# A change to a kernel

A Trainium2 kernel in raw Bass. Each change is traced through the code before it is run; then its result is given, and at the end why.

## The inputs

The reference program's inputs, by name, type and shape:

~~~text
L0_attn_x: float32 [4, 1024, 128]
L0_attn_w_q: float32 [128, 128]
L0_attn_w_k: float32 [128, 128]
L0_attn_w_v: float32 [128, 128]
L0_ffn_wg: float32 [128, 8]
L0_ffn_W: float32 [8, 128, 128]
L0_ffn_b: float32 [8, 128]
L1_attn_Wu: float32 [128, 128]
L1_attn_bu: float32 [128]
L1_attn_Wv: float32 [128, 128]
L1_attn_bv: float32 [128]
L1_attn_W1: float32 [64, 64]
L1_attn_b1: float32 [64]
L1_attn_W2: float32 [64, 64]
L1_attn_b2: float32 [64]
L1_attn_W3: float32 [64, 128]
L1_attn_b3: float32 [128]
L1_attn_Wo: float32 [128, 128]
L1_attn_bo: float32 [128]
L1_ffn_Wg: float32 [128, 8]
L1_ffn_W1: float32 [8, 128, 256]
L1_ffn_b1: float32 [8, 256]
L1_ffn_W2: float32 [8, 256, 128]
L1_ffn_b2: float32 [8, 128]
~~~

## The kernel

This version passes the check below. Parts that the changes do not touch are left out, as marked.

~~~python
from contextlib import ExitStack
import numpy as np
import concourse.bass as bass
from concourse import mybir
F32 = mybir.dt.float32
BF16 = mybir.dt.bfloat16
I32 = mybir.dt.int32
ALU = mybir.AluOpType
ACT = mybir.ActivationFunctionType
X = mybir.AxisListType.X
P = 128
D = 128
B, L = 4, 1024
T = B * L
NT = T // P
J = L // P
E = 8
CAP = T // E
H1 = 256
ROWW = D + 1
SLOTS0 = E * CAP
TILES0 = SLOTS0 // P
UNROLL = 8
HT = NT // 2
# ... lines 25 to 27 left out
FAR = 65536.0
FO = 64
KS = (0, 4, 2, 10, 1, 9, 5, 13)
NC = len(KS)
NFFT = 2 * L
RC = float(np.sqrt(0.5))
TC = float(np.cos(np.pi / 8))
TAU = float(np.tan(np.pi / 8))
HALF = 2
W = (B // HALF) * D
VGW = D + E
SCALE = float(D) ** -0.5
CONST = {}
# ... lines 41 to 48 left out
NCONST = _const_columns()
# ... lines 50 to 72 left out
    iv[0, 1, 0] = (-1.0) ** t
    iv[0, 2, 64:] = 2 * np.cos(th8).T
    iv[0, 3, 64:] = 2 * np.sin(th8).T
    iv[0] /= NFFT
    lay = lambda m: np.ascontiguousarray(m.transpose(2, 0, 1, 3).reshape(P, -1), np.float32)
    return lay(fw), lay(iv)
def rope_tables():
    theta = np.float32(10000.0 ** (-2.0 * (np.arange(D // 2) - 1.0) / D))
    ang = np.arange(L, dtype=np.float32)[:, None] * theta.astype(np.float32)[None, :]
    ang = ang.astype(np.float64)
    co = np.repeat(np.cos(ang), 2, axis=1).T
    si = np.repeat(np.sin(ang), 2, axis=1).T * np.where(np.arange(D) % 2, -1.0, 1.0)[:, None]
    return np.ascontiguousarray(np.stack([co, si], 1).reshape(P, -1), np.float32)
def position_table():
    pos = np.arange(L, dtype=np.float32)[:, None]
    div = np.exp(np.arange(0, FO, 2, dtype=np.float32) * np.float32(-(np.log(np.float32(10000.0)) / np.float32(FO))),
                 dtype=np.float64).astype(np.float32)
    ang = (pos * div.astype(np.float32)).astype(np.float32).astype(np.float64)
    pe = np.zeros((L, FO), np.float32)
    pe[:, 0::2] = np.sin(ang)
    pe[:, 1::2] = np.cos(ang)
    return np.ascontiguousarray(pe.T)
def constants():
    c = np.zeros((P, NCONST), np.float32)
    p = np.arange(P)
    put = lambda name, v: c.__setitem__((slice(None), slice(*CONST[name])), np.broadcast_to(v, (P, CONST[name][1] - CONST[name][0])))
    put("ident", np.eye(P))
    put("before", (p[:, None] < p[None, :]))
    put("mask", np.where(p[None, :] > p[:, None], -1e38, 0.0))
    e = np.arange(E)
    put("rank", E - e)
    put("e_cap", e * CAP)
    put("carry", np.tile(np.arange(NT) > 0, E))
    put("carry_half", np.tile(np.arange(HT) > 0, E))
    t = np.arange(L, dtype=np.float32).reshape(J, P).T
    put("decay", 0.5 * np.exp(np.float32(-0.01) * t))
    put("minus_half", -0.5)
    put("tile_no", np.arange(TILES1H))
    token = np.arange(T).reshape(NT, P).T
    c = c.view(np.int32)
    for name, v in (("token", token), ("token2", 2 * token), ("token2b", 2 * token + 1)):
        c[:, slice(*CONST[name])] = v
    return c.view(np.float32)
R0_REL, R0_OH, R0_CUM = 2, 6, 11
R1_AT, R1_STEPS = 15, 30
R1_REL, R1_M2, R1_OH, R1_CUM = 2, 7, 12, 18
def routing_step(h, step):
    return R1_AT + R1_STEPS * h + step
RAD_F = 22
N_L1W = E + 4
FILT_RADIX_AT, FILT_DFT_AT = 3, 6
SPLIT_AT = 9
GATES_AT = (24, 25, 29)
NORM_AT = {23: [(0, 0), (0, 1)], 24: [(1, 0), (1, 1)], 27: [(2, 0)], 28: [(2, 1)]}
COUNTS_AT = 27
PARTS = (slice(0, 96), slice(32, 64), slice(64, 96), slice(64, 96))
MOE0_FROM = 8
GROUP = CAP // P
ADD_BEFORE_MAX = {22: (4, 8), 23: (12, 16), 25: (20, 24), 29: (24, 28), 31: (28, 30)}
ADD_BEHIND_ROW = {21: (0, 4), 22: (8, 12), 24: (16, 20)}
ROUTING_BEFORE_MAX = {26: 6, 28: 8}
ROUTING_BEHIND_ROW = {26: 6, 27: 10, 28: R1_STEPS}
W_RING = 6
RING_PAIRS = W_RING // 2
W_COLS = H1 + 2 + 3 * D
B1_AT, W2_AT, B2_AT = H1, H1 + 2, H1 + 2 + 2 * D
PAIRS1 = TILES1 // 2
RING = (16, 15)
LAYER_TURNS = 16 * TILES0 // RING[0]
def turn(l, n):
    return 16 * (n // RING[l] + 1) + l * LAYER_TURNS
def projections_at(n):
    at = {1: [(0, 1)]}
    for b in range(1, B):
        at[J * b - 4] = [(b, 0)]
        at[J * b - 2] = [(b, 1)]
    return at.get(n, [])
def gates_at(n):
    return n in GATES_AT
def expert0_at(n):
    return [n - MOE0_FROM] if 0 <= n - MOE0_FROM < E else []
BV_AT, BU_AT, BO_AT = 0, D, 2 * D
NBIAS = 3 * D
PRELUDE = -3
VU_ORDER = (0, 1, 2, 3, 8, 9, 10, 11, 4, 5, 12, 13, 6, 7, 14, 15)
FORWARD_AT, INVERSE_AT, BACK_AT = (None, 4), (0, 8), (14, 21)
RADIX_FIRST = 10
RADIX_AT = {0: 6, 1: 6, 2: 5, 3: 5, 4: 1, 5: 1, 6: 1, 7: 1}
RADIX_AT.update({r: 5 if r in (8, 9, 10, 14, 15, 16) else 4 for r in range(8, 21)})
SUM_AT, SUM_PIECES = 26, 4
SCATTER_IN_PRELUDE, SCATTER_PIECES = 12, 2
NORM_IN_SCATTER = (4, 12)
FIRST_INV_MATS = {3: (0, 1), 5: (2, 3), 14: (4, 5, 6, 7)}
INV_MATS_AFTER, FW_MATS_AFTER = 24, 16
BACK_A_AFTER = 58
ISSUES_APART = 2
ISSUES_APART_IN_ROUNDS = 2
def conv_at(r):
    if r == PRELUDE:
        vu = [("vu", k) for k in range(len(VU_ORDER))]
        return (vu[:5] + [("t", 2 * B - 2), ("t", 2 * B - 1)] + vu[5:8] + [("g", B - 1)] + vu[8:12] + [("rc", 2)] + vu[12:]
                + [("fw", c) for c in range(NC)])
    if FORWARD_AT[1] <= r < FORWARD_AT[1] + NC // 2:
        return [("fw", NC + 2 * (r - FORWARD_AT[1]) + u) for u in range(2)]
    for h in range(HALF):
        at = INVERSE_AT[h]
        if at <= r < at + NC // 2:
            return [("inv", NC * h + 2 * (r - at) + u) for u in range(2)]
        k = r - BACK_AT[h]
        if 0 <= k <= 4:
            return ([("yt", 4 * h + k)] if k < 4 else []) + ([("wo", 4 * h + k - 1)] if k else [])
    return []
def two_layer_kernel(nc, x_in, cst_in, rope_in, fw_in, iv_in, pe_in, wqk_in, wvg_in, w0_in, b0_in,
                     fsmall_in, wv_in, wu_in, wg1_in, bvuo_in, wo_in,
                      w12_in, out):
    ctx = ExitStack()
    with ctx:
        def sb(name, shape, dt=F32):
            return ctx.enter_context(nc.sbuf_tensor(name, shape, dt))
        def ps(name, shape):
            return ctx.enter_context(nc.psum_tensor(name, shape, F32))
        def sem(name):
            return ctx.enter_context(nc.semaphore(name))
        slots0 = nc.dram_tensor("slots0", (SLOTS0, ROWW), F32, kind="Internal").ap()
        slots1 = nc.dram_tensor("slots1", (SLOTS1, ROWW), F32, kind="Internal").ap()
        moe0 = nc.dram_tensor("moe0", (T, D), F32, kind="Internal").ap()
        moe1 = nc.dram_tensor("moe1", (2 * T, D), F32, kind="Internal").ap()
        xres = sb("xres", [P, NT, D])
        row = sb("row", [P, NT, ROWW])
        xT = sb("xT", [P, T])
        cst = sb("cst", [P, NCONST])
        identb = sb("identb", [P, P], BF16)
        beforeb = sb("beforeb", [P, P], BF16)
        maskb = sb("maskb", [P, P], BF16)
        onesb = sb("onesb", [P, P], BF16)
        w0 = sb("w0", [P, E, D])
        bias = sb("bias", [P, NBIAS])
        biasb = sb("biasb", [P, NBIAS], BF16)
        pickb = sb("pickb", [P, P], BF16)
        w12 = sb("w12", [P, E, W_COLS])
        ring = sb("ring", [P, W_RING * W_COLS])
        wv = sb("wv", [P, D])
        wu = sb("wu", [P, D])
        wg1 = sb("wg1", [P, E])
# ... lines 217 to 254 left out
        WORK = 17408
        work = sb("work", [P, WORK])
        place = [0]
        def part(n, shape=None, **kw):
            a = work[:, place[0]:place[0] + n]
            place[0] += n
            assert place[0] <= WORK
            return a.rearrange(shape, **kw) if shape else a
# ... lines 263 to 302 left out
        S = [ps(f"psS{n}", [P, 2, 512]) for n in range(2)]
        TP = [ps(f"psT{n}", [P, 512]) for n in range(2)]
        O = [ps(f"psO{n}", [P, 512]) for n in range(2)]
        SB = [S[0][:, 0, :], S[0][:, 1, :], S[1][:, 0, :], S[1][:, 1, :]]
        def col(name, shape=None, **kw):
            a = cst[:, CONST[name][0]:CONST[name][1]]
            return a.rearrange(shape, **kw) if shape else a
        def table(k, half=None):
            a = tables[:, k, :, :].rearrange("p e i -> p (e i)")
            return (a if half is None else a[:, 0:E * HT]).rearrange("p (e i) -> p e i", e=E)
        def logits(half=None):
            a = lg[:, :, :].rearrange("p e i -> p (e i)")
            return (a if half is None else a[:, E * HT * half:E * HT * (half + 1)]).rearrange("p (e i) -> p e i", e=E)
        def one_hots(half=None):
            a = ohb[:, :, :].rearrange("p e i -> p (e i)")
            return a if half is None else a[:, 0:E * HT]
        REL, SCORE, EXPL, OH1, OH2, CUM = range(6)
        def ei(a):
            return a[:, :, :].rearrange("p e i -> p i e")
        def flat(a):
            return a[:, :, :].rearrange("p e i -> p (e i)")
        def over_e(a, n=NT):
            return a[:, 0:n].unsqueeze(1).to_broadcast([P, E, n])
        def over_i(name, n=NT):
            return col(name).unsqueeze(2).to_broadcast([P, E, n])
# ... lines 328 to 374 left out
        rope_done = sem("rope_done")
        s_full = sem("s_full")
        max_done = sem("max_done")
        exp_done = sem("exp_done")
        bias_done = sem("bias_done")
        pt_full = sem("pt_full")
        pt_act = sem("pt_act")
        pt_dve = sem("pt_dve")
        o_full = sem("o_full")
        rrec_done = sem("rrec_done")
        o_done = sem("o_done")
        xs_loaded = [sem(f"xs_loaded{m}") for m in range(RING[0])]
        sent_back = [sem(f"sent_back{m}") for m in range(RING[0])]
        e_t = [sem(f"e_t{l}") for l in range(2)]
        e_xT = [sem(f"e_xT{l}") for l in range(2)]
        e_y = [sem(f"e_y{l}") for l in range(2)]
        e_ys = [sem(f"e_ys{l}") for l in range(2)]
        e_w = sem("e_w")
        e_h = sem("e_h")
        e_ha = sem("e_ha")
        y0_loaded = [sem(f"y0_loaded{g}") for g in range(B)]
        y0_used = sem("y0_used")
        uvg_full = sem("uvg_full")
        uv_taken = sem("uv_taken")
        g_full = sem("g_full")
        lg1_done = sem("lg1_done")
        slot1_ready = sem("slot1_ready")
        expert_ready = sem("expert_ready")
        sent1 = [sem(f"sent1_{n}") for n in range(3)]
        ids2_done = sem("ids2_done")
        rad = sem("rad")
        x_full = sem("x_full")
        pmul = sem("pmul")
        x_free = sem("x_free")
        y_ready = sem("y_ready")
        b_full = sem("b_full")
        b_free = sem("b_free")
        conv_done = sem("conv_done")
        yt_full = sem("yt_full")
        yt_free = sem("yt_free")
        wo_full = sem("wo_full")
        wo_done = sem("wo_done")
        back_a_loaded = [sem(f"back_a_loaded{b}") for b in range(2)]
        back_loaded = [sem(f"back_loaded{n}") for n in range(NT // 8)]
        gated2 = sem("gated2")
        sums_a = sem("sums_a")
        out_a = sem("out_a")
        out_ready = sem("out_ready")
        stored = sem("stored")
        issued = sem("issued")
        T_USES, O_USES = [], []
        for n in range(NT):
            T_USES += [("p", n, c) for c in range((n % J + 4) // 4)]
            if n == FILT_RADIX_AT - 1:
                T_USES += [("h", 0), ("h", 1)]
            if n in (FILT_DFT_AT, FILT_DFT_AT + 1):
                T_USES += [("f", 2 * (n - FILT_DFT_AT) + u) for u in range(2)]
            if n:
                O_USES.append(("o", n - 1))
            T_USES += [("x", e) for e in expert0_at(n)]
            O_USES += [("y", e) for e in expert0_at(n - 1)]
            if gates_at(n):
                g = GATES_AT.index(n)
                T_USES += [("t", 2 * g), ("t", 2 * g + 1)]
                O_USES.append(("g", g))
            if n == COUNTS_AT:
                O_USES.append(("c", 1))
        O_USES.append(("o", NT - 1))
        T_AT = {use: u for u, use in enumerate(T_USES)}
        O_AT = {use: u for u, use in enumerate(O_USES)}
        SECOND = [n for n in range(NT) if n % J >= 4]
        def t_bank(*use):
            return TP[T_AT[use] % 2]
        def o_bank(*use):
            return O[O_AT[use] % 2]
        def pt_full_at(n, c):
            return sum(use[0] == "p" for use in T_USES[:T_AT[("p", n, c)] + 1])
        def wait_emptied(eng, uses, u):
            if u < 2:
                return
            kind, n, *c = uses[u - 2]
            if kind == "p":
                eng.wait_ge(*((pt_dve, SECOND.index(n) + 1) if c[0] else (pt_act, n + 1)))
            elif kind == "c":
                eng.wait_ge(rt, routing_step(n - 1, R1_CUM))
            else:
                if kind == "t":
                    n += 2 * B
                if kind == "h":
                    n = 4 * n + 3
                eng.wait_ge({"h": filt_v_done, "x": e_xT[0], "f": fs_free, "t": tr_free, "g": lg1_done, "o": o_done, "y": e_ys[0]}[kind], n + 1)
        C_USES = [use for r in range(PRELUDE, PAIRS1) for use in conv_at(r)]
        C_AT = {use: u for u, use in enumerate(C_USES)}
        def c_bank(*use):
            return SB[C_AT[use] % 4]
        def wait_c_emptied(eng, *use):
            if C_AT[use] < 4:
                return
            kind, n = C_USES[C_AT[use] - 4]
            if kind == "rc":
                eng.wait_ge(rt, routing_step(n - 1, R1_CUM))
            else:
                done = {"vu": uv_taken, "t": tr_free, "g": lg1_done, "fw": x_free, "inv": b_free, "yt": yt_free, "wo": wo_done}
                eng.wait_ge(done[kind], n + 1 + (2 * B if kind == "t" else 0))
        S_USES = [("pr", 0), ("pr", 1), ("s", 0)]
        for n in range(NT):
            for b, h in projections_at(n):
                S_USES += [("pr", 4 * b + 2 * h + u) for u in range(2)]
            if n + 1 < NT:
                S_USES.append(("s", n + 1))
        LAST_S, seen = {}, {}
        for use in S_USES:
            slot = use[1] % 2 if use[0] == "s" else (use[1] + 1) % 2
            LAST_S[use] = seen.get(slot)
            seen[slot] = use
        def wait_sent_back(eng, l, n):
            eng.wait_ge(sent_back[n % RING[l]], turn(l, n))
        def radix_forward(eng, steps, count, v, a, pm_, ej_, uv_):
            tt, stt = eng.tensor_tensor, eng.scalar_tensor_tensor
            def did(ins):
                ins.then_inc(steps, 1)
                count[0] += 1
                return count[0]
            def after(step):
                eng.wait_ge(steps, step)
# ... lines 500 to 571 left out
            def fill_slots(l, dst, n):
                for i in range(0, n, 8):
                    sp.dma_start(dst[i * P:(i + 8) * P, :].rearrange("(i p) w -> p i w", p=P),
                                 xs[:, :, :]).then_inc(slots_filled[l], 16)
# ... lines 576 to 580 left out
            def load_rows(l, src, n):
                m = n % RING[l]
                if n >= RING[l]:
                    wait_sent_back(sp, l, n - RING[l])
                sp.dma_start(row_slots[l][m], src[n * P:(n + 1) * P, :]).then_inc(xs_loaded[m], 16)
# ... lines 586 to 601 left out
            def wait_sent1(h):
                for s, n in zip(sent1, (HT // 2, HT // 2, HT)):
                    sp.wait_ge(s, 16 * n * (h + 1))
            def load_mats(c, src):
                sp.dma_start(mats[:, c, :, :], src[:, c * 4 * P:(c + 1) * 4 * P]).then_inc(mats_loaded[c], 16)
            def inverse_mats(h, c):
                sp.wait_ge(x_full, NC * h + c + 1)
                load_mats(c, iv_in)
# ... lines 610 to 643 left out
        def _(pool):
# ... lines 645 to 650 left out
            pool.tensor_copy(ids, col("token").bitcast(I32)).then_inc(ids_done, 1)
            def inverse_std(k, a=0, n=J):
                g = slice(J * (k % B) + a, J * (k % B) + a + n)
                pool.wait_ge(aggr_done, J * k + a + n)
                pool.tensor_scalar(veps[:, g], mv[:, g, 1], 1e-5, None, ALU.add).then_inc(veps_done, n)
                pool.wait_ge(veps_done, J * k + a + n)
                pool.tensor_tensor(rstd[:, g], veps[:, g], col("minus_half")[:, 0:n], ALU.pow).then_inc(rstd_done, n)
            n_issued = [0]
            def after_issue(apart=ISSUES_APART):
                n_issued[0] += 1
                if n_issued[0] % apart == 0:
                    pool.wait_ge(issued, n_issued[0])
            def dispatch(h, k, i):
                i += HT * h
                pool.indirect_dma_start(slots1[:, :], bass.IndirectOffsetOnAxis(ap=(slot1, slot2)[k][:, i:i + 1], axis=0),
                                        row[:, i, :], None, bounds_check=SLOTS1 - 1, oob_is_err=False,
                                        engine_sem=issued).then_inc(sent1[2 if k else i % HT // 8], 16)
                after_issue(ISSUES_APART_IN_ROUNDS if h else ISSUES_APART)
            def second_ids(h, g):
                at = slice(HT * h + 8 * g, HT * h + 8 * g + 8)
                pool.wait_ge(sent1[g], 16 * HT // 2 * (h + 1))
                pool.tensor_copy(ids[:, at], col("token2b").bitcast(I32)[:, at]).then_inc(ids_done, 1)
            def scatter_rows(dst, slots, bound, done):
                for i in range(NT):
                    pool.indirect_dma_start(dst[:, :], bass.IndirectOffsetOnAxis(ap=slots[:, i:i + 1], axis=0),
                                            row[:, i, :], None, bounds_check=bound, oob_is_err=False,
                                            engine_sem=issued).then_inc(done, 16)
                    after_issue()
            def send_back(l, n, dst, bound):
                m = n % RING[l]
                pool.wait_ge(e_ys[l], n // 2 + 1 if l else n // GROUP + 1)
                pool.wait_ge(xs_loaded[m], turn(l, n))
                pool.indirect_dma_start(
                    dst[:, :], bass.IndirectOffsetOnAxis(ap=row_slots[l][m][:, D:ROWW].bitcast(I32), axis=0),
                    ys[:, n % UNROLL, :], None, bounds_check=bound, oob_is_err=False,
                    engine_sem=issued).then_inc(sent_back[m], 16)
                after_issue(ISSUES_APART_IN_ROUNDS if l else ISSUES_APART)
            n_pool = [0]
            def times_x_plus_x(t):
                for op in (ALU.mult, ALU.add):
                    pool.tensor_tensor(t[0:FO, :], t[0:FO, :], hx[0:FO, :], op).then_inc(f_pool, 1)
                    n_pool[0] += 1
                    if op == ALU.mult:
                        pool.wait_ge(f_pool, n_pool[0])
            def filter_cubic(k):
                pool.wait_ge(f_act, 3 * k + 2)
                times_x_plus_x(ht)
            def filter_gelu(k):
                pool.wait_ge(f_act, 3 * k + 3)
                times_x_plus_x(hg)
            inverse_std(0)
            inverse_std(1)
            filter_cubic(0)
            inverse_std(2)
            inverse_std(3)
            filter_gelu(0)
            filter_cubic(1)
            filter_gelu(1)
            pool.wait_ge(xn_done, NT)
            pool.wait_ge(ids_done, 1)
            pool.wait_ge(slots_filled[0], 16 * TILES0 // 8)
            pool.wait_ge(slot0_ready, 1)
            scatter_rows(slots0, slot0, SLOTS0 - 1, sent0)
            pool.wait_ge(moe0_filled, 16 * NT // 8)
            for k in range(TILES0):
                send_back(0, k, moe0, T - 1)
            pool.wait_ge(sent0, 16 * NT)
            pool.tensor_copy(ids, col("token2").bitcast(I32)).then_inc(ids_done, 1)
            for g in range(B - 1):
                tiles = slice(J * g, J * g + J)
                inverse_std(B + g)
                pool.wait_ge(rstd_done, J * (B + g + 1))
                pool.tensor_tensor(nbias[:, tiles], mv[:, tiles, 0], rstd[:, tiles], ALU.mult).then_inc(neg_done, 1)
                pool.wait_ge(neg_done, g + 1)
                pool.tensor_scalar(nbias[:, tiles], nbias[:, tiles], -1.0, None, ALU.mult).then_inc(nbias_done, 1)
            pool.wait_ge(ids_done, 2)
            pool.wait_ge(xn_done, NT + NT // 2)
            pool.wait_ge(slots_filled[1], 16 * TILES1 // 8)
            pool.wait_ge(slot1_ready, 2)
            for i in range(HT):
                if i in NORM_IN_SCATTER:
                    inverse_std(2 * B - 1, J // 2 * NORM_IN_SCATTER.index(i), J // 2)
                dispatch(0, 0, i)
            for g in range(2):
                second_ids(0, g)
            pool.wait_ge(ids_done, 4)
            for i in range(HT):
                dispatch(0, 1, i)
            second_half = [(0, i) for i in range(HT)] + [(1, i) for i in range(HT)]
            def dispatch_second(j):
                k, i = second_half[j]
                if k and i == 0:
                    for g in range(2):
                        second_ids(1, g)
                    pool.wait_ge(ids_done, 6)
                dispatch(1, k, i)
            pool.wait_ge(xn_done, 2 * NT)
            pool.wait_ge(slot1_ready, 4)
            for j in range(SCATTER_IN_PRELUDE):
                dispatch_second(j)
            for p in range(PAIRS1):
                for n in (2 * p, 2 * p + 1):
                    send_back(1, n, moe1, 2 * T - 1)
                for j in range(SCATTER_PIECES):
                    at = SCATTER_IN_PRELUDE + SCATTER_PIECES * p + j
                    if at < 2 * HT:
                        dispatch_second(at)
        @block.scalar
        def _(act):
            act.dma_start(fw_small[0:FO + 1, :], fsmall_in).then_inc(filt_loaded, 16)
            act.dma_start(pe_sb[0:FO, :], pe_in).then_inc(filt_loaded, 16)
            act.wait_ge(cst_loaded, 16)
            for o, name in ((identb, "ident"), (beforeb, "before"), (maskb, "mask")):
                act.activation(o[:, :], col(name), ACT.Copy).then_inc(casts_done, 1)
            def take_transposes(k0):
                for u in range(2):
                    act.wait_ge(tr_full, k0 + u + 1)
                    act.activation(xT[:, 512 * ((k0 + u) % 8):512 * ((k0 + u) % 8) + 512], TP[u][:, :],
                                   ACT.Copy).then_inc(tr_free, 1)
            def take_values(g):
                take_transposes(2 * g)
                for u in range(4):
                    n = 4 * g + u
                    i = 2 * n
                    act.wait_ge(vg_full, n + 1)
                    pv = O[n % 2][:, 0:2 * VGW].rearrange("p (i w) -> p i w", w=VGW)
                    act.activation(vsb[:, i:i + 2, :], pv[:, :, 0:D], ACT.Copy)
                    act.activation(lg[:, :, i:i + 2].rearrange("p e i -> p i e"), pv[:, :, D:VGW],
                                   ACT.Copy).then_inc(vg_free, 1)
            def filter_layer(k):
                act.wait_ge(f_full, k + 1)
                act.activation(hx[0:FO, :], S[k][0:FO, :, :].rearrange("p a m -> p (a m)"), ACT.Identity,
                               bias=(f1b, f2b)[k], scale=(1.0, 0.5)[k]).then_inc(f_act, 1)
                act.wait_ge(f_act, 3 * k + 1)
                act.activation(ht[0:FO, :], hx[0:FO, :], ACT.Square, scale=float(np.sqrt(0.044715))).then_inc(f_act, 1)
            def filter_tanh(k):
                act.wait_ge(f_pool, 4 * k + 2)
                act.activation(hg[0:FO, :], ht[0:FO, :], ACT.Tanh, scale=float(np.sqrt(2 / np.pi))).then_inc(f_act, 1)
            act.wait_ge(filt_loaded, 32)
            filter_layer(0)
# ... lines 791 to 797 left out
            def filter_values():
                act.wait_ge(f_full, 3)
                for j in range(J):
                    act.activation(filt_v[:, j, :], t_bank("h", j // 4)[:, (j % 4) * D:(j % 4) * D + D], ACT.Copy,
                                   scale=col("decay")[:, j:j + 1]).then_inc(filt_v_done, 1)
            def filter_spectrum(u):
                act.wait_ge(fs_full, u + 1)
                act.activation(hspec[:, 2 * u:2 * u + 2, :, :].rearrange("p c a d -> p (c a d)"),
                               t_bank("f", u)[:, :], ACT.Copy).then_inc(fs_free, 1)
            def filter_class0():
                act.wait_ge(fs_free, 4)
                for a in range(2):
                    act.activation(hspec0[:, a, :, :], hspec[:, 0, a, :].unsqueeze(1).to_broadcast([P, 2, D]),
                                   ACT.Copy).then_inc(hspec_done, 1)
                act.wait_ge(hspec_done, 2)
                act.activation(hspec0[0:1, 1, :, :], hspec0[0:1, 1, :, :], ACT.Copy, scale=0.0).then_inc(hspec_done, 1)
                act.activation(hspec0[0:1, 0, 1, :], hspec[0:1, 0, 1, :], ACT.Copy).then_inc(hspec_done, 1)
            def split_bias(k):
                act.wait_ge(bias_loaded, 16)
                if k:
                    act.wait_ge(split_sub, k)
                act.activation(biasb[PARTS[k], :], bias[PARTS[k], :], ACT.Copy).then_inc(split_done, 1)
            def exp_rows(n):
                i = n % J
                act.wait_ge(bias_done, n + 1)
                if n >= 2:
                    act.wait_ge(pt_full, pt_full_at(n - 2, (i - 2) % J // 4))
                act.activation(prob[n % 2][:, 0:(i + 1) * P],
                               S[n % 2][:, :, :].rearrange("p a m -> p (a m)")[:, 0:(i + 1) * P], ACT.Exp,
                               bias=negmax[:, n:n + 1], scale=SCALE,
                               accum_out=rsum[:, n:n + 1]).then_inc(exp_done, 1)
            def take_pt(n):
                act.wait_ge(pt_full, pt_full_at(n, 0))
                if n >= 2:
                    act.wait_ge(o_full, n - 1)
                k = min(4, n % J + 1)
                act.activation(pT[n % 2][:, 0:k, :].rearrange("p j q -> p (j q)"), t_bank("p", n, 0)[:, 0:k * P],
                               ACT.Copy).then_inc(pt_act, 1)
            def norm_rows(g, part):
                act.wait_ge(nbias_done, g + 1)
                for i in range(J * g + 4 * part, J * g + 4 * part + 4):
                    act.activation(row[:, i, 0:D], xres[:, i, :], ACT.Identity, bias=nbias[:, i:i + 1],
                                   scale=rstd[:, i:i + 1]).then_inc(xn_done, 1)
            def take_transposed(u, bank):
                act.wait_ge(tr_full, 2 * B + u + 1)
                act.activation(xT[:, 512 * u:512 * u + 512], bank[:, :], ACT.Copy).then_inc(tr_free, 1)
            def take_gates(g, bank):
                act.wait_ge(g_full, g + 1)
                act.activation(ei(logits(g // 2))[:, J * (g % 2):J * (g % 2) + J, :],
                               bank[:, 0:J * E].rearrange("p (i e) -> p i e", e=E), ACT.Copy).then_inc(lg1_done, 1)
            def routing_exp(h):
                act.wait_ge(rt, routing_step(h, R1_REL))
                act.activation(flat(table(EXPL, h)), flat(table(REL, h)), ACT.Exp).then_inc(rt_exp, 1)
            def second_exp(h):
                act.wait_ge(rt, routing_step(h, R1_M2))
                act.activation(em2[:, 0:HT], m2[:, 0:HT], ACT.Exp).then_inc(rt_exp, 1)
            def copy_weights(p):
                act.wait_ge(expert_ready, 1 + 2 * p // TILES1H)
                if p >= RING_PAIRS:
                    act.wait_ge(e_ys[1], p - RING_PAIRS + 1)
                for t in range(2):
                    n = 2 * p + t
                    e = act.value_load(expert[0:1, n:n + 1], min_val=0, max_val=E - 1)
                    act.activation(pair_w[p % RING_PAIRS][:, t, :],
                                   w12[:, bass.ds(e, 1), :].rearrange("p e h -> p (e h)"), ACT.Copy).then_inc(e_w, 1)
            exp_rows(0)
            for n in range(NT):
                take_pt(n)
                if n + 1 < NT:
                    exp_rows(n + 1)
                if n == FILT_RADIX_AT - 1:
                    filter_values()
                if n in (FILT_DFT_AT, FILT_DFT_AT + 1):
                    for u in range(2):
                        filter_spectrum(2 * (n - FILT_DFT_AT) + u)
                if n == FILT_DFT_AT + 2:
                    filter_class0()
                if 0 <= n - SPLIT_AT < 2 * len(PARTS) and (n - SPLIT_AT) % 2 == 0:
                    split_bias((n - SPLIT_AT) // 2)
                for g, part in NORM_AT.get(n, []):
                    norm_rows(g, part)
                if gates_at(n):
                    g = GATES_AT.index(n)
                    for u in (2 * g, 2 * g + 1):
                        take_transposed(u, t_bank("t", u))
                    take_gates(g, o_bank("g", g))
                if n == COUNTS_AT - 1:
                    routing_exp(0)
                if n == COUNTS_AT:
                    second_exp(0)
                for e in expert0_at(n):
                    act.wait_ge(e_t[0], e + 1)
                    if e >= 2:
                        act.wait_ge(e_y[0], e - 1)
                    act.activation(xsT0[e % 2], t_bank("x", e)[:, :], ACT.Copy).then_inc(e_xT[0], 1)
            def take_projection(u):
                act.wait_ge(uvg_full, u + 1)
                if u == 8:
                    act.wait_ge(y0_used, NT)
                unit = VU_ORDER[u]
                q = unit % 8
                b, j = divmod(4 * q, J)
                o = vv[b // 2][:, j:j + 4, (b % 2) * D:(b % 2 + 1) * D] if unit < 8 else uu[:, 4 * q:4 * q + 4, :]
                act.activation(o, c_bank("vu", u).rearrange("p (t d) -> p t d", d=D), ACT.Copy).then_inc(uv_taken, 1)
            def take_inverse(v):
                act.wait_ge(b_full, v + 1)
                act.activation(spec[v // NC][:, v % NC, :, :].rearrange("p a w -> p (a w)"),
                               c_bank("inv", v), ACT.Copy).then_inc(b_free, 1)
            def take_y(q):
                act.wait_ge(yt_full, q + 1)
                act.activation(yT[:, 512 * q:512 * q + 512], c_bank("yt", q), ACT.Copy).then_inc(yt_free, 1)
            def take_rows(p):
                act.wait_ge(e_t[1], p + 1)
                if p >= 2:
                    act.wait_ge(e_h, p - 1)
                act.activation(xsT[:, p % 2, :], TP[0][:, 0:2 * P], ACT.Copy).then_inc(e_xT[1], 1)
            def hidden(p):
                act.wait_ge(e_h, p + 1)
                if p:
                    act.wait_ge(e_y[1], p)
                for k in range(4):
                    last = act.activation(hT[:, k, :], TP[1][:, k * P:(k + 1) * P], ACT.Relu,
                                          bias=pair_w[p % RING_PAIRS][:, k // 2, B1_AT + k % 2:B1_AT + k % 2 + 1])
                last.then_inc(e_ha, 1)
            act.wait_ge(y0_used, (B - 1) * J)
            for r in range(PRELUDE, PAIRS1):
                if 0 <= r + 2 < PAIRS1:
                    copy_weights(r + 2)
                for kind, k in conv_at(r):
                    if kind == "vu":
                        take_projection(k)
                    if kind == "t":
                        take_transposed(k, c_bank("t", k))
                    if kind == "g":
                        take_gates(k, c_bank("g", k))
                        routing_exp(1)
                    if kind == "rc":
# ... lines 935 to 951 left out
        def _(pe):
            def mm(o, lhsT, rhs, start=True, stop=True):
                return pe.matmul(o, lhsT, rhs, start=start, stop=stop)
# ... lines 955 to 974 left out
            def routing_counts(k, bank):
                half = k - 1 if k else None
                pe.wait_ge(rt, routing_step(half, R1_OH) if k else R0_OH)
                n = E * (HT if k else NT)
                mm(bank[:, 0:n], beforeb[:, :], one_hots(half))
                mm(bank[:, n:2 * n], onesb[:, :], one_hots(half)).then_inc(rt_mm, 1)
            def filter_layer(k):
                if k:
                    pe.wait_ge(f_pool, 4 * k)
                if k < 2:
                    for h in range(2):
                        r = (pe_sb[0:FO, :], hg[0:FO, :])[k][:, 512 * h:512 * h + 512]
                        last = mm(S[k][0:FO, h, :], (f1w, f2w)[k], r)
                else:
                    pe.wait_ge(twos_done, 1)
                    for j in range(J):
                        if j % 4 == 0:
                            wait_emptied(pe, T_USES, T_AT[("h", j // 4)])
                        last = mm(t_bank("h", j // 4)[:, (j % 4) * P:(j % 4) * P + P], hg[0:FO + 1, j * P:(j + 1) * P], f3w)
                last.then_inc(f_full, 1)
            def dft(o, a, c, s):
                for n in range(2):
                    mm(o[n], mats[:, c, 2 * n, :], a[:, 0, :], stop=False)
                    last = mm(o[n], mats[:, c, 2 * n + 1, :], a[:, 1, :], start=False)
                last.then_inc(s, 1) if s else None
            def filter_spectrum(u):
                pe.wait_ge(fw_loaded, 16)
                pe.wait_ge(rad_f, RAD_F)
                wait_emptied(pe, T_USES, T_AT[("f", u)])
                for c in (2 * u, 2 * u + 1):
                    o = t_bank("f", u)[:, 256 * (c % 2):256 * (c % 2) + 256].rearrange("p (a w) -> p a w", a=2)
                    dft([o[:, 0, :], o[:, 1, :]], filt_spec[:, c, :, :], c, fs_full if c % 2 else None)
            def project(b, h):
                for u in (2 * h, 2 * h + 1):
                    n = 4 * b + u
                    slot = S[(n + 1) % 2]
                    wait_scores_bank(("pr", n))
                    for a in range(2):
                        last = mm(slot[:, a, :], wqk[:, 2 * (u % 2) + a, :],
                                  xT[:, b * L + 512 * (u // 2):b * L + 512 * (u // 2) + 512])
                    last.then_inc(pr_full, 1)
            def scores(n):
                b, i = n // J, n % J
                wait_scores_bank(("s", n))
                pe.wait_ge(rope_done, 4 * b + (2 if i < 4 else 4))
                q = qk[b % 2][:, 0, i * P:(i + 1) * P]
                for c in range((i + 4) // 4):
                    w = min(512, (i + 1) * P - 512 * c)
                    diagonal = c == i // 4
                    last = mm(S[n % 2][:, c, 0:w], q, qk[b % 2][:, 1, 512 * c:512 * c + w], stop=not diagonal)
                    if diagonal:
                        last = mm(S[n % 2][:, c, w - P:w], identb[:, :], maskb[:, :], start=False)
                last.then_inc(s_full, 1)
            def wait_scores_bank(use):
                before = LAST_S[use]
                if before is not None:
                    kind, n = before
                    pe.wait_ge(*((rope_mul, 2 * n + 2) if kind == "pr" else (exp_done, n + 1)))
            def transpose_probs(n):
                i = n % J
                pe.wait_ge(exp_done, n + 1)
                for c in range((i + 4) // 4):
                    wait_emptied(pe, T_USES, T_AT[("p", n, c)])
                    for j in range(4 * c, min(4 * c + 4, i + 1)):
                        last = pe.transpose(t_bank("p", n, c)[:, (j - 4 * c) * P:(j - 4 * c + 1) * P],
                                            prob[n % 2][:, j * P:(j + 1) * P], ident)
                    last.then_inc(pt_full, 1)
            def weigh_values(n):
                b, i = n // J, n % J
                wait_emptied(pe, O_USES, O_AT[("o", n)])
                pe.wait_ge(pt_act, n + 1)
                for j in range(i + 1):
                    if j == 4:
                        pe.wait_ge(pt_dve, SECOND.index(n) + 1)
                    last = mm(o_bank("o", n)[:, 0:D], pT[n % 2][:, j, :], vsb[:, b * J + j, :], start=j == 0, stop=j == i)
                last.then_inc(o_full, 1)
            def transpose_norms(u, bank):
                for q in range(4):
                    pe.wait_ge(xn_done, NT + 4 * u + q + 1)
                    last = pe.transpose(bank[:, q * P:(q + 1) * P], row[:, 4 * u + q, 0:D], ident)
                last.then_inc(tr_full, 1)
            def gates(g, bank):
                pe.wait_ge(l1_w_loaded, 16 * N_L1W)
                for i in range(J * g, J * g + J):
                    pe.wait_ge(tr_free, 2 * B + i // 4 + 1)
                    last = mm(bank[:, (i % J) * E:(i % J) * E + E], xT[:, i * P:(i + 1) * P], wg1[:, :])
                last.then_inc(g_full, 1)
            def expert0_rows(e):
                wait_emptied(pe, T_USES, T_AT[("x", e)])
                for t in range(GROUP):
                    k = GROUP * e + t
                    pe.wait_ge(xs_loaded[k % RING[0]], turn(0, k))
                    last = pe.transpose(t_bank("x", e)[:, t * P:(t + 1) * P], row_slots[0][k % RING[0]][:, 0:D], ident)
                last.then_inc(e_t[0], 1)
            def expert0_out(e):
                pe.wait_ge(moe0_w_loaded, 32)
                pe.wait_ge(e_xT[0], e + 1)
                wait_emptied(pe, O_USES, O_AT[("y", e)])
                for t in range(GROUP):
                    last = mm(o_bank("y", e)[:, t * D:(t + 1) * D], xsT0[e % 2][:, t * P:(t + 1) * P], w0[:, e, :])
                last.then_inc(e_y[0], 1)
            pe.wait_ge(filt_loaded, 32)
            filter_layer(0)
            pe.wait_ge(cst_loaded, 16)
            pe.wait_ge(w_a_loaded, 16)
            for g in range(B):
                transpose_tokens(g)
                values_and_gates(g)
            pe.wait_ge(casts_done, 3)
            pe.wait_ge(ones_done, 2)
            filter_layer(1)
            pe.wait_ge(vg_free, 16)
            routing_counts(0, O[0])
            pe.wait_ge(rope_loaded, 32)
            pe.wait_ge(f_act, 4)
            project(0, 0)
            pe.wait_ge(rt, R0_CUM)
            scores(0)
            for n in range(NT):
                for b, h in projections_at(n):
                    project(b, h)
                if n + 1 < NT:
                    scores(n + 1)
                transpose_probs(n)
                if n == FILT_RADIX_AT - 1:
                    filter_layer(2)
                if n in (FILT_DFT_AT, FILT_DFT_AT + 1):
                    for u in range(2):
                        filter_spectrum(2 * (n - FILT_DFT_AT) + u)
                if n:
                    weigh_values(n - 1)
                for e in expert0_at(n):
                    expert0_rows(e)
                for e in expert0_at(n - 1):
                    expert0_out(e)
                if gates_at(n):
                    g = GATES_AT.index(n)
                    for u in (2 * g, 2 * g + 1):
                        wait_emptied(pe, T_USES, T_AT[("t", u)])
                        transpose_norms(u, t_bank("t", u))
                    wait_emptied(pe, O_USES, O_AT[("g", g)])
                    gates(g, o_bank("g", g))
                if n == COUNTS_AT:
                    wait_emptied(pe, O_USES, O_AT[("c", 1)])
                    routing_counts(1, o_bank("c", 1))
            weigh_values(NT - 1)
            def project_vu(u):
                wait_c_emptied(pe, "vu", u)
                unit = VU_ORDER[u]
                o = c_bank("vu", u)
                for t in range(4):
                    i = 4 * (unit % 8) + t
                    mm(o[:, t * D:(t + 1) * D], pickb[0:96, :], biasb[0:96, (BV_AT, BU_AT)[unit // 8]:(BV_AT, BU_AT)[unit // 8] + D],
                       stop=False)
                    last = mm(o[:, t * D:(t + 1) * D], xT[:, i * P:(i + 1) * P], (wv, wu)[unit // 8][:, :], start=False)
                last.then_inc(uvg_full, 1)
            pe.wait_ge(exp_done, NT)
            pe.wait_ge(split_done, len(PARTS))
            pe.wait_ge(pick_done, 4)
            def forward(u):
                if u % NC == 0:
                    pe.wait_ge(rad, RAD_F * (u // NC + 1))
                pe.wait_ge(*((mats_loaded[u % NC], 32) if u >= NC else (fw_loaded, 16)))
                wait_c_emptied(pe, "fw", u)
                o = c_bank("fw", u)
                dft([o[:, 0:W], o[:, W:2 * W]], spec[u // NC][:, u % NC, :, :], u % NC, x_full)
            def inverse(v):
                hf, c = divmod(v, NC)
                pe.wait_ge(y_ready, v + 1)
                pe.wait_ge(mats_loaded[c], (16, 48)[hf])
                wait_c_emptied(pe, "inv", v)
                o = c_bank("inv", v)
                dft([o[:, 0:W], o[:, W:2 * W]], spec[hf][:, c, :, :], c, b_full)
            def transpose_y(q):
                if q % 4 == 0:
                    pe.wait_ge(conv_done, 2 * (q // 4) + 2)
                wait_c_emptied(pe, "yt", q)
                for t in range(4):
                    b, j = divmod(4 * q + t, J)
                    last = pe.transpose(c_bank("yt", q)[:, t * P:(t + 1) * P],
                                        vv[b // 2][:, j, (b % 2) * D:(b % 2 + 1) * D], ident)
                last.then_inc(yt_full, 1)
            def project_y(q):
                pe.wait_ge(yt_free, q + 1)
                wait_c_emptied(pe, "wo", q)
                for t in range(4):
                    i = 4 * q + t
                    o = c_bank("wo", q)[:, t * D:(t + 1) * D]
                    mm(o, pickb[0:96, :], biasb[0:96, BO_AT:BO_AT + D], stop=False)
                    last = mm(o, yT[:, i * P:(i + 1) * P], wo[:, :], start=False)
                last.then_inc(wo_full, 1)
            def expert_rows(p):
# ... lines 1167 to 1223 left out
        def _(dve):
# ... lines 1225 to 1234 left out
            def norm_rows(k, a=0, n=J):
                g = k % B
                dve.wait_ge(rstd_done, J * k + a + n)
                for i in range(J * g + a, J * g + a + n):
                    ts(row[:, i, 0:D], xres[:, i, :], mv[:, i, 0:1], rstd[:, i:i + 1], ALU.subtract,
                       ALU.mult).then_inc(xn_done, 1)
            def norms(k0):
                norm_stats(k0)
                for k in range(k0 + 1, k0 + B):
                    norm_stats(k)
                    norm_rows(k - 1)
                norm_rows(k0 + B - 1)
            n_rt = [0]
            def rstep(ins):
                ins.then_inc(rt, 1)
                n_rt[0] += 1
                yield
                dve.wait_ge(rt, n_rt[0])
            def best_expert(half, n):
                src, rel, score = logits(half), table(REL, half), table(SCORE, half)
                yield from rstep(dve.tensor_reduce(m1[:, 0:n], ei(src), X, ALU.max))
                yield from rstep(tt(rel[:, :, :], src[:, :, :], over_e(m1, n), ALU.subtract))
                yield from rstep(stt(score[:, :, :], rel[:, :, :], 0.0, over_i("rank", n), ALU.is_ge, ALU.mult))
                yield from rstep(dve.tensor_reduce(best[:, 0:n], ei(score), X, ALU.max))
                yield from rstep(tt(table(OH1, half)[:, :, :], score[:, :, :], over_e(best, n), ALU.is_equal))
            def inverse_sum(half, n, gate):
                yield from rstep(dve.tensor_reduce(best[:, 0:n], ei(table(EXPL, half)), X, ALU.add))
                yield from rstep(dve.reciprocal(gate, best[:, 0:n]))
# ... lines 1263 to 1319 left out
            def take(steps, count):
                for _ in range(count):
                    next(steps, None)
            def finish(steps):
                for _ in steps:
                    pass
            n_rad = [0]
            def did(ins):
                ins.then_inc(rad, 1)
                n_rad[0] += 1
                return n_rad[0]
            def after(step):
                dve.wait_ge(rad, step)
# ... lines 1333 to 1412 left out
                def add(n):
                    u = n % 4
                    dve.wait_ge(rope_mul, 2 * (n + 1))
                    o = qk[b % 2][:, u % 2, 512 * (u // 2):512 * (u // 2) + 512]
                    tt(o, o, rtmp[:, n % 2, :], ALU.add).then_inc(rope_done, 1)
# ... lines 1418 to 1436 left out
            def take_pt(n):
                if n not in SECOND:
                    return
                dve.wait_ge(pt_full, pt_full_at(n, 1))
                dve.wait_ge(o_full, n - 1)
                k = n % J + 1 - 4
                dve.tensor_copy(pT[n % 2][:, 4:4 + k, :].rearrange("p j q -> p (j q)"),
                                t_bank("p", n, 1)[:, 0:k * P]).then_inc(pt_dve, 1)
            def attention_row(n):
                dve.wait_ge(o_full, n + 1)
                dve.wait_ge(rrec_done, n + 1)
                stt(xres[:, n, :], o_bank("o", n)[:, 0:D], rrec[:, n:n + 1], xres[:, n, :], ALU.mult,
                    ALU.add).then_inc(o_done, 1)
# ... lines 1450 to 1456 left out
            def add_experts(i):
                g, j = divmod(i, J)
                dve.wait_ge(y0_loaded[g], 16)
                dve.wait_ge(o_done, i + 1)
                stt(xres[:, i, :], y0_groups[g][:, j, :], gate0[:, i:i + 1], xres[:, i, :], ALU.mult, ALU.add).then_inc(y0_used, 1)
            def tile_stats(i):
                dve.wait_ge(y0_used, i + 1)
                dve.bn_stats(stats[:, i, :], xres[:, i, :]).then_inc(stats_done, 1)
            def tile_aggr(i):
                dve.wait_ge(stats_done, NT + i + 1)
                dve.bn_aggr(mv[:, i, :], stats[:, i, :]).then_inc(aggr_done, 1)
            def add_tiles(first, end):
                for stage in (add_experts, tile_stats, tile_aggr):
                    for i in range(first, end):
                        stage(i)
# ... lines 1472 to 1476 left out
            for n in range(NT):
                for b, h in projections_at(n):
                    rotate(b, h)
                if n == FILT_RADIX_AT:
                    dve.wait_ge(filt_v_done, J)
                if n in ADD_BEFORE_MAX:
                    add_tiles(*ADD_BEFORE_MAX[n])
                take(first_routing, ROUTING_BEFORE_MAX.get(n, 0))
                if n + 1 < NT:
                    row_max(n + 1)
# ... lines 1487 to 1498 left out
                for e in expert0_at(n - 1):
                    dve.wait_ge(moe0_w_loaded, 32)
                    expert0_bias(e)
                if n in ADD_BEHIND_ROW:
                    add_tiles(*ADD_BEHIND_ROW[n])
                take(first_routing, ROUTING_BEHIND_ROW.get(n, 0))
                if n == NT - 1:
                    norm_rows(2 * B - 1, 0, J // 2)
# ... lines 1507 to 1554 left out
            def add_y(q):
                dve.wait_ge(wo_full, q + 1)
                r_ = xres[:, 4 * q:4 * q + 4, :]
                tt(r_, c_bank("wo", q).rearrange("p (t d) -> p t d", d=D), r_, ALU.add).then_inc(wo_done, 1)
# ... lines 1559 to 1600 left out
def kernel(**inputs):
# ... lines 1602 to 1635 left out
    for name, v in args.items():
        v = np.ascontiguousarray(v)
        arrays[f"in_{name}"] = v
        aps.append(nc.dram_tensor(f"in_{name}", v.shape, mybir.dt.from_np(v.dtype), kind="ExternalInput").ap())
    aps.append(nc.dram_tensor("out", (B, L, D), F32, kind="ExternalOutput").ap())
# ... lines 1641 to 1643 left out
~~~

## The check

Each version is built for the chip and then run in the instruction-level simulator with its race detector on. The run must end, and the outputs must be finite and agree with the reference within bounds. A version can fail by a data race, a semaphore race, a deadlock, NaN or inf, wrong values, a read of memory that it has not written, or a refusal by the build. The simulator fills memory that was never written with NaN and refuses most reads of bytes that still belong to an earlier tile.

## Change 1, to the kernel above

~~~diff
--- before.py
+++ after.py
@@ -122,16 +122,17 @@
 N_L1W = E + 4
 FILT_RADIX_AT, FILT_DFT_AT = 3, 6
 SPLIT_AT = 9
-GATES_AT = (24, 25, 29)
-NORM_AT = {23: [(0, 0), (0, 1)], 24: [(1, 0), (1, 1)], 27: [(2, 0)], 28: [(2, 1)]}
-COUNTS_AT = 27
+TOKENS_AT = (23, 24, 29)
+GATES_AT = (23, 24, 29)
+NORM_AT = {22: [(0, 0), (0, 1)], 23: [(1, 0), (1, 1)], 28: [(2, 0), (2, 1)]}
+COUNTS_AT = 25
 PARTS = (slice(0, 96), slice(32, 64), slice(64, 96), slice(64, 96))
 MOE0_FROM = 8
 GROUP = CAP // P
-ADD_BEFORE_MAX = {22: (4, 8), 23: (12, 16), 25: (20, 24), 29: (24, 28), 31: (28, 30)}
-ADD_BEHIND_ROW = {21: (0, 4), 22: (8, 12), 24: (16, 20)}
-ROUTING_BEFORE_MAX = {26: 6, 28: 8}
-ROUTING_BEHIND_ROW = {26: 6, 27: 10, 28: R1_STEPS}
+ADD_BEFORE_MAX = {22: (8, 16), 27: (20, 24), 29: (24, 28), 31: (28, 30)}
+ADD_BEHIND_ROW = {21: (0, 8), 26: (16, 20)}
+ROUTING_BEFORE_MAX = {26: R1_STEPS}
+ROUTING_BEHIND_ROW = {24: 12, 25: 10}
 W_RING = 6
 RING_PAIRS = W_RING // 2
 W_COLS = H1 + 2 + 3 * D
@@ -160,8 +161,8 @@
 RADIX_AT = {0: 6, 1: 6, 2: 5, 3: 5, 4: 1, 5: 1, 6: 1, 7: 1}
 RADIX_AT.update({r: 5 if r in (8, 9, 10, 14, 15, 16) else 4 for r in range(8, 21)})
 SUM_AT, SUM_PIECES = 26, 4
-SCATTER_IN_PRELUDE, SCATTER_PIECES = 12, 2
-NORM_IN_SCATTER = (4, 12)
+SCATTER_IN_PRELUDE, SCATTER_PIECES = 20, 2
+NORM_IN_SCATTER = (6, 14, 24)
 FIRST_INV_MATS = {3: (0, 1), 5: (2, 3), 14: (4, 5, 6, 7)}
 INV_MATS_AFTER, FW_MATS_AFTER = 24, 16
 BACK_A_AFTER = 58
@@ -424,6 +425,8 @@
         issued = sem("issued")
         T_USES, O_USES = [], []
         for n in range(NT):
+            if n in TOKENS_AT:
+                T_USES += [("t", 2 * TOKENS_AT.index(n) + u) for u in range(2)]
             T_USES += [("p", n, c) for c in range((n % J + 4) // 4)]
             if n == FILT_RADIX_AT - 1:
                 T_USES += [("h", 0), ("h", 1)]
@@ -435,7 +438,6 @@
             O_USES += [("y", e) for e in expert0_at(n - 1)]
             if gates_at(n):
                 g = GATES_AT.index(n)
-                T_USES += [("t", 2 * g), ("t", 2 * g + 1)]
                 O_USES.append(("g", g))
             if n == COUNTS_AT:
                 O_USES.append(("c", 1))
@@ -716,20 +718,24 @@
                 send_back(0, k, moe0, T - 1)
             pool.wait_ge(sent0, 16 * NT)
             pool.tensor_copy(ids, col("token2").bitcast(I32)).then_inc(ids_done, 1)
-            for g in range(B - 1):
+            def second_norm(g):
                 tiles = slice(J * g, J * g + J)
                 inverse_std(B + g)
                 pool.wait_ge(rstd_done, J * (B + g + 1))
                 pool.tensor_tensor(nbias[:, tiles], mv[:, tiles, 0], rstd[:, tiles], ALU.mult).then_inc(neg_done, 1)
                 pool.wait_ge(neg_done, g + 1)
                 pool.tensor_scalar(nbias[:, tiles], nbias[:, tiles], -1.0, None, ALU.mult).then_inc(nbias_done, 1)
+            second_norm(0)
+            second_norm(1)
             pool.wait_ge(ids_done, 2)
             pool.wait_ge(xn_done, NT + NT // 2)
             pool.wait_ge(slots_filled[1], 16 * TILES1 // 8)
             pool.wait_ge(slot1_ready, 2)
             for i in range(HT):
-                if i in NORM_IN_SCATTER:
-                    inverse_std(2 * B - 1, J // 2 * NORM_IN_SCATTER.index(i), J // 2)
+                if i == NORM_IN_SCATTER[0]:
+                    second_norm(2)
+                if i in NORM_IN_SCATTER[1:]:
+                    inverse_std(2 * B - 1, J // 2 * (NORM_IN_SCATTER.index(i) - 1), J // 2)
                 dispatch(0, 0, i)
             for g in range(2):
                 second_ids(0, g)
@@ -874,12 +880,14 @@
                     filter_class0()
                 if 0 <= n - SPLIT_AT < 2 * len(PARTS) and (n - SPLIT_AT) % 2 == 0:
                     split_bias((n - SPLIT_AT) // 2)
+                if n in TOKENS_AT:
+                    g = TOKENS_AT.index(n)
+                    for u in (2 * g, 2 * g + 1):
+                        take_transposed(u, t_bank("t", u))
                 for g, part in NORM_AT.get(n, []):
                     norm_rows(g, part)
                 if gates_at(n):
                     g = GATES_AT.index(n)
-                    for u in (2 * g, 2 * g + 1):
-                        take_transposed(u, t_bank("t", u))
                     take_gates(g, o_bank("g", g))
                 if n == COUNTS_AT - 1:
                     routing_exp(0)
@@ -1095,6 +1103,11 @@
                     project(b, h)
                 if n + 1 < NT:
                     scores(n + 1)
+                if n in TOKENS_AT:
+                    g = TOKENS_AT.index(n)
+                    for u in (2 * g, 2 * g + 1):
+                        wait_emptied(pe, T_USES, T_AT[("t", u)])
+                        transpose_norms(u, t_bank("t", u))
                 transpose_probs(n)
                 if n == FILT_RADIX_AT - 1:
                     filter_layer(2)
@@ -1109,9 +1122,6 @@
                     expert0_out(e)
                 if gates_at(n):
                     g = GATES_AT.index(n)
-                    for u in (2 * g, 2 * g + 1):
-                        wait_emptied(pe, T_USES, T_AT[("t", u)])
-                        transpose_norms(u, t_bank("t", u))
                     wait_emptied(pe, O_USES, O_AT[("g", g)])
                     gates(g, o_bank("g", g))
                 if n == COUNTS_AT:
~~~

### Trace

1. Hunks in order.
 a. Schedule constants: new `TOKENS_AT = (23, 24, 29)`; `GATES_AT` (24,25,29) becomes (23,24,29); `NORM_AT`, `COUNTS_AT` (27 to 25), `ADD_*` and `ROUTING_*` move.
 b. `SCATTER_IN_PRELUDE` goes from 12 to 20; `NORM_IN_SCATTER` goes from (4,12) to (6,14,24).
 c. `T_USES`: the two "t" uses of a group move from the gates block to the front of turn n, ahead of "p" (banks TP[0], TP[1]).
 d. Pool: the loop over three groups becomes `second_norm(g)`; group 2 moves into the first scatter loop (`veps`, `rstd`, `nbias`).
 e. ScalarE: `take_transposed` moves to a `TOKENS_AT` block ahead of `norm_rows`.
 f. TensorE: `transpose_norms` moves ahead of `transpose_probs(n)`; its old place in the gates block is removed.

2. Sizes. T = 4096, NT = 32, J = 8, HT = 16, B = 4. `tr_free` gets 8 increments from the four `take_transposes` calls at the start (2B = 8). After that only `take_transposed` raises it: u = 0 makes 9, u = 1 makes 10.

3. Hunk a, adds. Do the tiles still arrive before their norms? `ADD_BEHIND_ROW[21]` covers 0..7, `ADD_BEFORE_MAX[22]` 8..15, then 16..19 at 26, 20..23 at 27, 24..27 at 29 and 28..29 at 31. The ranges ascend without a gap up to 30, as the counting waits on `y0_used` need. The left-over 30 and 31 fall in lines left out, and the old table also ended at 30.

4. Hunk a, norms. ScalarE at n = 22 runs `norm_rows(0, 0)` and `(0, 1)`, waiting `nbias_done >= 1`. Pool's `second_norm(0)` needs `aggr_done >= 40`, which VectorE supplies behind row 21. `o_done` for rows 0..7 is long past. No cycle appears here. `xn_done` reaches NT + 8 = 40 before turn 23, which is what `transpose_norms(0)` and `(1)` at PE turn 23 wait for.

5. Hunk c, bank order around turn 23. Turn 22 has i = 6, so it gives `("p",22,0)` and `("p",22,1)`. Experts 0..7 occupy turns 8..15 only, so no "x" use follows. Turn 23 then gives `("t",0)`, `("t",1)`, `("p",23,0)`, `("p",23,1)`, since (7 + 4)//4 = 2. Each use takes the bank of the use two before it: "t" 0 replaces `("p",22,0)`, "t" 1 replaces `("p",22,1)`, `("p",23,0)` replaces `("t",0)`.

6. Is the PE order consistent with that list? PE turn 23: `scores(24)`, then `transpose_norms(0)` and `(1)`, then `transpose_probs(23)`. Yes. For "t" 0, `wait_emptied` asks `pt_act >= 23`, raised by ScalarE `take_pt(22)`. For "t" 1 it asks `pt_dve >= SECOND.index(22) + 1`. Both belong to the earlier turn, so both transposes can run, and `tr_full` rises to 10.

7. Now `transpose_probs(23)`, c = 0. `wait_emptied(pe, T_USES, T_AT[("p", 23, 0)])` takes `uses[u - 2] = ("t", 0)`. Kind "t" adds 2B to n, so PE executes `wait_ge(tr_free, 9)`. That needs ScalarE to have finished `take_transposed(0)`.

8. Where is ScalarE at that point? Its turn body begins `take_pt(n)`, then `exp_rows(n + 1)`, later the new block `if n in TOKENS_AT:` with `take_transposed(u, t_bank("t", u))`. `take_pt(23)` begins `act.wait_ge(pt_full, pt_full_at(23, 0))`. `pt_full_at` counts every "p" use up to and including `("p",23,0)`, and `pt_full` is raised by `last.then_inc(pt_full, 1)` in `transpose_probs`. So ScalarE, at the head of turn 23, waits for the transposition that PE has not issued.

9. Could another place release either side? `tr_free` stands at 8: no `take_transposed` call precedes turn 23, and the `conv_at` calls come after the ScalarE loop. `pt_full` has no other increment in the printed lines, and the value asked counts this very use. The Trainium skill's PSUM page states that the ScalarE queue is strict FIFO, so the later `take_transposed(0)` cannot pass the blocked `take_pt(23)`. PE waits for `tr_free >= 9`, ScalarE waits for `pt_full`, and each increment lies behind the other's wait. The cycle is closed, and it does not depend on timing.

10. Was the old order free of this? There the "t" uses followed "p" in `T_USES`, in PE and in ScalarE alike, so the first wait on "t" fell in the next turn, after `take_transposed` on ScalarE. The move changed PE to tokens-then-probs while ScalarE kept probs-then-tokens. That mismatch is the cause.

11. Hunk b and d, the scatter. The first loop is `for i in range(HT)`, so i runs 0..15. `NORM_IN_SCATTER[0] = 6` calls `second_norm(2)`. `i = 14` has index 1, giving `inverse_std(7, 0, 4)`. `i = 24` is never reached, so `inverse_std(7, 4, 4)` is never issued. Does anything need it? `rstd_done` would stop at 8·7 + 4 = 60, and rows 28..31 could not all get their second norm from the printed calls; Pool later waits `xn_done, 2 * NT` = 64. VectorE's call for the second half of those rows is in lines left out, but its own form waits `rstd_done >= 64`. This would be a second hang, later than the first.

12. Hunk d, remaining. `second_norm(2)` at i = 6 sits after `slot1_ready >= 2`; `COUNTS_AT` = 25 and adds 16..23 finish by turn 27, ahead of the ScalarE norms of group 2 at turn 28. The inner routing counts depend on lines left out, so `slot1_ready` timing is not settled here, and it is not needed.

13. Weighing. The earliest fault is at turn 23: PE at `("p",23,0)` against ScalarE at `take_pt(23)`, certain on every schedule. The unreachable index 24 would hang later. No wrong value or race is met before turn 23 in the printed lines: the bank waits hold up to that point. The forecast is a deadlock in which the run never ends.

Verdict before the run: it deadlocks (chance of passing: 2 in 100).

### Result

The version deadlocked.

~~~text
DeadlockException: Deadlock detected!
simulate(): machine quiescent with 21 timeline(s) still parked — deadlock:
  Core 0: PE waits for ACT, ACT waits for PE.
  Core 0: PE is stuck at I-4468 (Matmult, kernel.py:1047): tr_free (Sem135) is 8 and must be >= 9. ACT I-1743 (Activation, kernel.py:849) would add 1, but comes 4 instructions after I-1737, where ACT is stuck; 7 more instructions would add to it.
  Core 0: ACT is stuck at I-1737 (EventSemaphore, just before kernel.py:840): pt_full (Sem162) is 34 and must be >= 35. PE I-4471 (Matmult, kernel.py:1047) would add 1, but comes 3 instructi
~~~

## Trying a fix

Step 9 found it: PE I-4468 holds tr_free at 8 of 9, ACT I-1737 holds pt_full at 34 of 35; the message's last line is cut. ScalarE must take tokens before `take_pt(n)`, matching PE. Step 11's unreachable 24 needs its call in the next scatter loop.

~~~diff
--- before.py
+++ after.py
@@ -742,4 +742,6 @@
             pool.wait_ge(ids_done, 4)
             for i in range(HT):
+                if HT + i in NORM_IN_SCATTER:
+                    inverse_std(2 * B - 1, J // 2, J // 2)
                 dispatch(0, 1, i)
             second_half = [(0, i) for i in range(HT)] + [(1, i) for i in range(HT)]
@@ -869,4 +871,8 @@
             exp_rows(0)
             for n in range(NT):
+                if n in TOKENS_AT:
+                    g = TOKENS_AT.index(n)
+                    for u in (2 * g, 2 * g + 1):
+                        take_transposed(u, t_bank("t", u))
                 take_pt(n)
                 if n + 1 < NT:
@@ -881,8 +887,4 @@
                 if 0 <= n - SPLIT_AT < 2 * len(PARTS) and (n - SPLIT_AT) % 2 == 0:
                     split_bias((n - SPLIT_AT) // 2)
-                if n in TOKENS_AT:
-                    g = TOKENS_AT.index(n)
-                    for u in (2 * g, 2 * g + 1):
-                        take_transposed(u, t_bank("t", u))
                 for g, part in NORM_AT.get(n, []):
                     norm_rows(g, part)
~~~

At turns 23, 24 and 29 ScalarE now empties both token banks before it waits for the probabilities, in PE's order; the norms come one turn earlier. Index 24 becomes i = 8 of the second scatter loop and brings `rstd_done` to 64. The remaining risk is in left-out lines: the routing steps run two turns earlier, and group 2's norm now waits for `slots_filled[1]` and `slot1_ready`. A pass is likelier than not. Chance of passing: 80 in 100.

The patched version passed the check.

The pass confirms that the patch breaks the cycle and that no later fault showed, with the left-out routing lines included; the patched version was not run on a chip. It cures the fault by reordering ScalarE, with no wait loosened. At turns 23, 24 and 29 `exp_rows(n + 1)` now stands behind the token copies. The call for index 24 was never run alone, so its need rests on the printed counts.

## Why change 1 failed

The deciding rule, that an in-order engine cannot reach the increment behind its own blocked wait, rests on the Trainium skill's PSUM page: the ScalarE queue is strict FIFO and MATMULs start in program order. Before the change, the probabilities of a turn came ahead of its tokens in the bank list and on both engines; the change put tokens first in the list and on PE, but not on ScalarE. With the same semaphore waits a chip would hang too (not run).

The trace in hindsight. The forecast was right, and steps 7 to 9 decided it.

Step 10 is false in "the first wait on "t" fell in the next turn": in the old order `gates(0, ...)` in turn 24 itself waits `tr_free` >= 9. That was safe because `transpose_probs(24)` had already been issued ahead of it. Only the bank wait, at `("p",25,0)`, fell in the next turn.

Step 11's second fault holds on the printed lines, but no run showed it: the first run stopped before it, and the patched version already has the missing call. The VectorE half of step 11 and the timing in step 12 rested on left-out lines.

To carry over. When the uses of a rotating buffer are reordered, check that no producer's wait for an emptied buffer needs a consumer call that stands, on its in-order engine, behind a wait for something the producer issues only later. Taking the uses in the producer's order is the simple way to avoid this; another order is safe where no such cycle of waits arises.
